# A change to a kernel

A Trainium2 kernel in raw Bass. Each change is traced through the code before it is run; then its result is given, and at the end why.

## The inputs

From the reference program:

~~~python
kernel_name = 'mk_cond_resid_d2_seqx_r8_3fe478'
~~~

The reference program's inputs, by name, type and shape:

~~~text
x: float32 [8, 128, 128]
itok_B_0_8: int32 [8]
itok_B_0_2: int32 [8]
L0_cond_W1: float32 [10, 128, 32]
L0_cond_b1: float32 [10, 32]
L0_cond_W2: float32 [10, 32, 128]
L0_cond_b2: float32 [10, 128]
L0_cond_gamma: float32 [10, 128]
L0_cond_beta: float32 [10, 128]
L1_cond_expert_wi: float32 [4, 128, 512]
L1_cond_expert_wo: float32 [4, 512, 128]
L1_cond_share_wi: float32 [3, 128, 512]
L1_cond_share_wo: float32 [3, 512, 128]
L1_cond_gate_vecs: float32 [3, 4]
L1_cond_gate_w1: float32 [512, 128]
L1_cond_gate_w2: float32 [128, 4]
~~~

## The kernel

This version passes the check below.

~~~python
from contextlib import ExitStack
import concourse.bass as bass
from concourse import mybir
def conditional_residual_mlps(
    nc: bass.Bass,
    x: bass.AP,
    language: bass.AP,
    kind: bass.AP,
    W1: bass.AP,
    b1: bass.AP,
    W2: bass.AP,
    b2: bass.AP,
    gamma: bass.AP,
    beta: bass.AP,
    expert_wi: bass.AP,
    expert_wo: bass.AP,
    share_wi: bass.AP,
    share_wo: bass.AP,
    gate_vecs: bass.AP,
    gate_w1: bass.AP,
    gate_w2: bass.AP,
    out: bass.AP,
):
    f32 = mybir.dt.float32
    f32r = mybir.dt.float32r
    i32 = mybir.dt.int32
    ALU = mybir.AluOpType
    ACT = mybir.ActivationFunctionType
    AX = mybir.AxisListType
    B, S, D = x.shape
    L, _, A = W1.shape
    E, _, F = expert_wi.shape
    SH = share_wi.shape[0]
    T = gate_vecs.shape[0]
    G = SH + 1
    P = 128
    HB = P // A
    NH = B // HB
    HT = HB * S
    FC = F // P
    M = SH + E
    EPS = 1e-5
    assert S == P and D == P and HT == 512 and E == T + 1 and NH == 2 and FC == 4
    ORDER = [[0, 1, 2, 3, 4, 5, 6], [3, 4, 5, 6, 0, 1, 2]]
    RUNS = [(h, m) for h in range(NH) for m in ORDER[h]]
    UNITS = [(r, c) for r in range(len(RUNS)) for c in range(FC)]
    LAST = len(RUNS) - 1
    HALF_RUNS = M
    WARM, WARM_A, WARM_B = 8, 2, 4
    NBUF = 3
    AHEAD = NBUF - 1
    PAIR = 2
    PAIRS = B // PAIR
    EARLY = 2
    FIRST = (LAST - EARLY) * FC - 3
    GATES = [HALF_RUNS * FC + 3, (LAST - EARLY + 1) * FC + 1]
    RESULTS = [8, 10, 12, 14]
    ctx = ExitStack()
    with ctx:
        def sb(name, shape, dt=f32):
            return ctx.enter_context(nc.sbuf_tensor(name, shape, dt))
        def sem(name):
            return ctx.enter_context(nc.semaphore(name))
        x_in = sb("x_in", [P, B, D])
        lang_p = sb("lang_p", [P, B], i32)
        kind_p = sb("kind_p", [P, B], i32)
        W1s = sb("W1s", [P, B, A])
        W2s = sb("W2s", [P, NH, D])
        b1_l = sb("b1_l", [L, HB, A])
        par_l = sb("par_l", [L, 3, D])
        gv = sb("gv", [P, T, E])
        gw1 = sb("gw1", [P, G, D])
        gw2 = sb("gw2", [P, G])
        w_raw = sb("w_raw", [P, 2, M, F])
        ident = sb("ident", [P, P])
        ones = sb("ones", [P, P])
        lang_no = sb("lang_no", [L, 1])
        one = sb("one", [1, 2])
        lang_f = sb("lang_f", [L, B])
        onehot = sb("onehot", [L, B])
        cols_c = sb("cols_c", [P, 3, B])
        warm = sb("warm", [P, HT], mybir.dt.bfloat16)
        xT = sb("xT", [P, B * S])
        hbd = sb("hbd", [P, NH, HT])
        xT_beta = sb("xT_beta", [P, B * S])
        z = sb("z", [P, B, D])
        stats = sb("stats", [P, B, 6])
        mv = sb("mv", [P, B, 2])
        minus_half = sb("minus_half", [P, PAIR])
        ve = sb("ve", [P, B])
        rstd = sb("rstd", [P, B])
        x1T = sb("x1T", [P, B * S])
        x1h = sb("x1h", [P, B * S], f32r)
        x1l = sb("x1l", [P, B * S], f32r)
        wh = sb("wh", [P, 2, M, F], f32r)
        wl = sb("wl", [P, 2, M, F], f32r)
        hh = sb("hh", [P, NBUF, HT], f32r)
        hl = sb("hl", [P, NBUF, HT], f32r)
        first_h = sb("first_h", [P, EARLY, FC * HB])
        first_out = sb("first_out", [P, EARLY, HB])
        mix = sb("mix", [P, G, B * S])
        gq = sb("gq", [P, T, E])
        gm = sb("gm", [P, T])
        gs = sb("gs", [P, T])
        kind_f = sb("kind_f", [P, B])
        wt = sb("wt", [P, 2, T, B])
        wexp = sb("wexp", [P, E, B])
        gprod = sb("gprod", [P, NH, HB, G])
        gmax = sb("gmax", [P, NH, HB])
        ge = sb("ge", [P, NH, HB, G])
        gsum = sb("gsum", [P, NH, HB])
        grec = sb("grec", [P, NH, HB])
        g = sb("g", [P, NH, HB, G])
        prod = sb("prod", [P, G, S])
        prod2 = sb("prod2", [P, G // 2, S])
        prod1 = sb("prod1", [P, S])
        comb = sb("comb", [P, B, S])
        o_sb = sb("o_sb", [P, B, D])
        bank = [ctx.enter_context(nc.psum_tensor(f"bank{n}", [P, 512], f32)) for n in range(8)]
        h_ps = bank[0:NBUF]
        b1_ps = bank[1]
        cols_ps = bank[0]
        acc = bank[3:5]
        xt_ps = bank[5]
        w1_ps = bank[6]
        y_ps = [bank[7], bank[5]]
        zt_ps = [bank[1:3], [bank[6], bank[5]]]
        gh_ps = bank[6]
        gl_ps = bank[7]
        t_ps = [bank[5], bank[7]]
        fh_ps = bank[6]
        fo_ps = fh_ps[:, EARLY * FC * HB:]
        s_lang, s_kind, s_b1in, s_par, s_gv, s_gate = (
            sem(n) for n in ("s_lang", "s_kind", "s_b1in", "s_par", "s_gv", "s_gate"))
        s_x = [sem(f"s_x_half{h}") for h in range(NH)]
        s_w1 = [sem(f"s_w1_half{h}") for h in range(NH)]
        s_w2 = [sem(f"s_w2_half{h}") for h in range(NH)]
        s_wi = [sem(f"s_wi{m}") for m in range(M)]
        s_wo = [sem(f"s_wo{m}") for m in range(M)]
        s_ident = sem("s_ident")
        s_gb = sem("s_gb")
        s_ones = sem("s_ones")
        s_langno = sem("s_langno")
        s_zero = sem("s_zero")
        s_onehot = sem("s_onehot")
        s_warm = sem("s_warm")
        s_one = sem("s_one")
        s_cols = sem("s_cols")
        s_colsc = sem("s_colsc")
        s_xt = sem("s_xt")
        s_xtc = sem("s_xtc")
        s_h0 = sem("s_h0")
        s_h0a = [sem(f"s_h0a{h}") for h in range(NH)]
        s_y = sem("s_y")
        s_xb = sem("s_xb")
        s_stat = sem("s_stat")
        s_mv = sem("s_mv")
        s_rstd = sem("s_rstd")
        s_z = sem("s_z")
        s_zt = sem("s_zt")
        s_x1 = sem("s_x1")
        s_x1h = sem("s_x1h")
        s_fm, s_fh, s_fo, s_foc = (sem(n) for n in ("s_fm", "s_fh", "s_fo", "s_foc"))
        s_x1l = sem("s_x1l")
        s_wh = [sem(f"s_wh{m}") for m in range(M)]
        s_wl = [sem(f"s_wl{m}") for m in range(M)]
        s_mm1 = sem("s_mm1")
        s_hh = sem("s_hh")
        s_hl = sem("s_hl")
        s_mm2 = sem("s_mm2")
        s_out = sem("s_out")
        s_gvq = sem("s_gvq")
        s_gve = sem("s_gve")
        s_gvp = sem("s_gvp")
        s_wexp = sem("s_wexp")
        s_ga = sem("s_ga")
        s_gp = sem("s_gp")
        s_gl = sem("s_gl")
        s_gd = sem("s_gd")
        s_ge = sem("s_ge")
        s_g = sem("s_g")
        s_comb = sem("s_comb")
        s_ot = sem("s_ot")
        s_o = sem("s_o")
        s_store = sem("s_store")
        s_part = sem("s_part")
        s_dve = sem("s_dve")
        s_pool = sem("s_pool")
        def half(h):
            return slice(h * HB, (h + 1) * HB)
        def cols(h):
            return slice(h * HT, (h + 1) * HT)
        def seq(b):
            return slice(b * S, (b + 1) * S)
        def pair(n):
            return slice(n * PAIR * S, (n + 1) * PAIR * S)
        def on_all(row):
            return row.rearrange("(a b) -> a b", a=1).to_broadcast([P, B])
        READS = [1 if m < SH else HB for _, m in RUNS]
        READS[LAST] = HB
        def reads_until(r):
            return sum(READS[:r + 1])
        block = ctx.enter_context(nc.Block())
        def load_adapters(engine, h, js):
            langs = [engine.value_load(lang_p[0:1, h * HB + j:h * HB + j + 1], min_val=0, max_val=L - 1) for j in js]
            for j, lang in zip(js, langs):
                engine.dma_start(W1s[:, h * HB + j, :],
                                 W1[bass.ds(lang, 1), :, :].rearrange("l d a -> (l d) a")).then_inc(s_w1[h], 16)
            for j, lang in zip(js, langs):
                engine.dma_start(W2s[A * j:A * j + A, h, :],
                                 W2[bass.ds(lang, 1), :, :].rearrange("l a d -> (l a) d")).then_inc(s_w2[h], 16)
        @block.sync
        def _(sp):
            sp.dma_start(lang_p[:, :], on_all(language)).then_inc(s_lang, 16)
            sp.dma_start(x_in[:, half(0), :], x[half(0), :, :].rearrange("b s d -> s b d")).then_inc(s_x[0], 16)
            def load_wi(m):
                src = share_wi[m, :, :] if m < SH else expert_wi[m - SH, :, :]
                sp.dma_start(w_raw[:, 0, m, :], src).then_inc(s_wi[m], 16)
            def load_wo(m):
                src = share_wo[m, :, :] if m < SH else expert_wo[m - SH, :, :]
                sp.dma_start(w_raw[:, 1, m, :].rearrange("p (c d) -> p c d", d=D),
                             src.rearrange("(c p) d -> p c d", p=P)).then_inc(s_wo[m], 16)
            load_wi(0)
            sp.wait_ge(s_lang, 16)
            load_adapters(sp, 0, (0, 1))
            sp.dma_start(x_in[:, half(1), :], x[half(1), :, :].rearrange("b s d -> s b d")).then_inc(s_x[1], 16)
            load_wo(0)
            load_wi(1)
            load_wo(1)
            load_adapters(sp, 1, range(HB))
            for m in range(2, M):
                load_wi(m)
                load_wo(m)
            sp.dma_start(gw1[:, :, :], gate_w1.rearrange("(i p) d -> p i d", p=P)).then_inc(s_gate, 16)
            sp.dma_start(gw2[:, :], gate_w2).then_inc(s_gate, 16)
            for n in range(PAIRS):
                b = slice(n * PAIR, (n + 1) * PAIR)
                sp.wait_ge(s_o, PAIR * (n + 1))
                sp.dma_start(out[b, :, :].rearrange("b s d -> s b d"), o_sb[:, b, :]).then_inc(s_store, 16)
            sp.wait_ge(s_store, 16 * PAIRS)
        @block.gpsimd
        def _(pool):
            chain = [0]
            def link(ins):
                chain[0] += 1
                ins.then_inc(s_pool, 1)
                pool.wait_ge(s_pool, chain[0])
            nc.gpsimd.iota(lang_no[:, :], pattern=[[0, 1]], base=0, channel_multiplier=1,
                           allow_small_or_imprecise_dtypes=True).then_inc(s_langno, 1)
            link(nc.gpsimd.memset(ident[:, :], 0.0))
            nc.gpsimd.affine_select(out=ident[:, :], in_=ident[:, :], compare_op=ALU.not_equal, fill=1.0,
                                    base=0, pattern=[[-1, P]], channel_multiplier=1).then_inc(s_ident, 1)
            pool.dma_start(par_l[:, 1, :], gamma).then_inc(s_gb, 16)
            pool.dma_start(par_l[:, 2, :], beta).then_inc(s_gb, 16)
            pool.dma_start(gv[:, :, :].rearrange("p t e -> p (t e)"),
                           gate_vecs.rearrange("(o t) e -> o (t e)", o=1).to_broadcast([P, T * E])).then_inc(s_gv, 16)
            pool.dma_start(kind_p[:, :], on_all(kind)).then_inc(s_kind, 16)
            link(nc.gpsimd.memset(minus_half[:, :], -0.5))
            def inverse_deviation(n):
                pool.wait_ge(s_mv, PAIR * (n + 1))
                b = slice(n * PAIR, (n + 1) * PAIR)
                link(nc.gpsimd.tensor_scalar(ve[:, b], mv[:, b, 1], EPS, None, ALU.add))
                nc.gpsimd.tensor_tensor(rstd[:, b], ve[:, b], minus_half[:, :], ALU.pow).then_inc(s_rstd, 1)
            def weights_low(m):
                for k in range(2):
                    pool.wait_ge(s_wh[m], k + 1)
                    nc.gpsimd.tensor_tensor(wl[:, k, m, :], w_raw[:, k, m, :], wh[:, k, m, :].bitcast(f32),
                                            ALU.subtract).then_inc(s_wl[m], 1)
            inverse_deviation(0)
            inverse_deviation(1)
            weights_low(1)
            weights_low(2)
            inverse_deviation(2)
            inverse_deviation(3)
            pool.wait_ge(s_kind, 16)
            link(nc.gpsimd.tensor_copy(kind_f[:, :], kind_p[:, :]))
            pool.wait_ge(s_gvp, 1)
            for k in range(2):
                for t in range(T):
                    dst = wexp[:, E - 1 if k else 0, :] if t == (T - 1) * k else wt[:, k, t, :]
                    link(nc.gpsimd.tensor_scalar(dst, kind_f[:, :], float(t), gq[:, t, t + k:t + k + 1],
                                                 ALU.is_equal, ALU.mult))
            nc.gpsimd.tensor_tensor(wexp[:, 1:E - 1, :], wt[:, 0, 1:T, :], wt[:, 1, 0:T - 1, :],
                                    ALU.add).then_inc(s_wexp, 1)
            for m in range(SH, M):
                weights_low(m)
            pool.wait_ge(s_g, 1)
            for b in range(HB):
                link(nc.gpsimd.tensor_tensor(prod[:, :, :], mix[:, :, seq(b)],
                                             g[:, 0, b, :].unsqueeze(2).to_broadcast([P, G, S]), ALU.mult))
                link(nc.gpsimd.tensor_tensor(prod2[:, :, :], prod[:, 0:2, :], prod[:, 2:4, :], ALU.add))
                link(nc.gpsimd.tensor_tensor(prod1[:, :], prod2[:, 0, :], prod2[:, 1, :], ALU.add))
                nc.gpsimd.tensor_tensor(comb[:, b, :], prod1[:, :], x1T[:, seq(b)], ALU.add).then_inc(s_comb, 1)
            pool.wait_ge(s_g, 2)
            b = B - 1
            link(nc.gpsimd.tensor_tensor(prod[:, 0:2, :], mix[:, 0:2, seq(b)],
                                         g[:, 1, HB - 1, 0:2].unsqueeze(2).to_broadcast([P, 2, S]), ALU.mult))
            link(nc.gpsimd.tensor_tensor(prod1[:, :], prod[:, 0, :], prod[:, 1, :], ALU.add))
            link(nc.gpsimd.tensor_tensor(prod2[:, 0, :], prod1[:, :], x1T[:, seq(b)], ALU.add))
            pool.wait_ge(s_out, reads_until(LAST - 1))
            link(nc.gpsimd.tensor_tensor(prod[:, 2, :], mix[:, 2, seq(b)],
                                         g[:, 1, HB - 1, 2:3].to_broadcast([P, S]), ALU.mult))
            nc.gpsimd.tensor_tensor(comb[:, b, :], prod2[:, 0, :], prod[:, 2, :], ALU.add).then_inc(s_part, 1)
        @block.scalar
        def _(act):
            act.dma_start(b1_l[:, :, :], b1.rearrange("l (r a) -> l r a", r=1).to_broadcast([L, HB, A])).then_inc(s_b1in, 16)
            act.dma_start(par_l[:, 0, :], b2).then_inc(s_par, 16)
            act.wait_ge(s_one, 1)
            nc.scalar.activation(one[:, 1:2], one[:, 0:1], ACT.Exp)
            act.wait_ge(s_lang, 16)
            load_adapters(act, 0, (2, 3))
            def add_beta(h):
                act.wait_ge(s_colsc, 2)
                act.wait_ge(s_xtc, h + 1)
                for b in range(h * HB, (h + 1) * HB):
                    nc.scalar.activation(xT_beta[:, seq(b)], xT[:, seq(b)], ACT.Identity,
                                         bias=cols_c[:, 2, b:b + 1]).then_inc(s_xb, 1)
            def adapter_relu(h, js):
                act.wait_ge(s_h0, h + 1)
                act.wait_ge(s_colsc, 1)
                act.wait_ge(s_zero, 1)
                for j in js:
                    rows = slice(A * j, A * j + A)
                    nc.scalar.activation(hbd[rows, h, seq(j)], w1_ps[rows, seq(j)], ACT.Relu,
                                         bias=cols_c[rows, 0, h * HB + j:h * HB + j + 1]).then_inc(s_h0a[h], 1)
            def x1_high(n):
                act.wait_ge(s_x1, n + 1)
                nc.scalar.activation(x1h[:, pair(n)], x1T[:, pair(n)], ACT.Copy).then_inc(s_x1h, 1)
            def weights_high(m, k):
                act.wait_ge((s_wi, s_wo)[k][m], 16)
                nc.scalar.activation(wh[:, k, m, :], w_raw[:, k, m, :], ACT.Copy).then_inc(s_wh[m], 1)
            def hidden_high(u):
                act.wait_ge(s_mm1, u + 1)
                if u >= NBUF:
                    act.wait_ge(s_mm2, u - NBUF + 1)
                nc.scalar.activation(hh[:, u % NBUF, :], h_ps[u % NBUF][:, :], ACT.Relu).then_inc(s_hh, 1)
            def shared_output(r):
                h, m = RUNS[r]
                act.wait_ge(s_mm2, (r + 1) * FC)
                act.wait_ge(s_out, reads_until(r - 1)) if r else None
                nc.scalar.activation(mix[:, 1 + m, cols(h)], acc[r % 2][:, :], ACT.Copy).then_inc(s_out, 1)
            def gate_exp(h):
                act.wait_ge(s_gd, h + 1)
                nc.scalar.activation(ge[:, h, :, :], ge[:, h, :, :], ACT.Exp).then_inc(s_ge, 1)
            def first_relu():
                act.wait_ge(s_fm, 1)
                nc.scalar.activation(first_h[:, :, :].rearrange("p k n -> p (k n)"), fh_ps[:, 0:EARLY * FC * HB],
                                     ACT.Relu).then_inc(s_fh, 1)
            def first_output():
                act.wait_ge(s_fo, 1)
                nc.scalar.activation(first_out[:, :, :].rearrange("p k n -> p (k n)"), fo_ps[:, 0:EARLY * HB],
                                     ACT.Copy).then_inc(s_foc, 1)
            def result(b):
                act.wait_ge(s_ot, b + 1)
                nc.scalar.activation(o_sb[:, b, :], t_ps[b % 2][:, 0:S], ACT.Copy).then_inc(s_o, 1)
            weights_high(0, 0)
            adapter_relu(0, (0, 1))
            add_beta(0)
            weights_high(0, 1)
            act.wait_ge(s_gvq, 1)
            nc.scalar.activation(gq[:, :, :], gq[:, :, :], ACT.Exp).then_inc(s_gve, 1)
            act.wait_ge(s_xt, 2)
            nc.scalar.activation(xT[:, cols(1)], xt_ps[:, :], ACT.Copy).then_inc(s_xtc, 1)
            weights_high(1, 0)
            add_beta(1)
            weights_high(1, 1)
            x1_high(0)
            x1_high(1)
            for u, (r, c) in enumerate(UNITS):
                hidden_high(u)
                if u in (2, 3):
                    adapter_relu(1, (2 * u - 4, 2 * u - 3))
                if u in (16, 17):
                    x1_high(u - 14)
                if r < M - 2 and c in (0, 1):
                    weights_high(r + 2, c)
                if c == 2 and r and RUNS[r - 1][1] < SH:
                    shared_output(r - 1)
                for h in range(NH):
                    if u == GATES[h] + 3:
                        gate_exp(h)
                if u - AHEAD - GATES[0] in RESULTS:
                    result(RESULTS.index(u - AHEAD - GATES[0]))
                if u == FIRST + 2:
                    first_relu()
                if u == FIRST + 5:
                    first_output()
            for b in range(HB, B):
                result(b)
        @block.vector
        def _(dve):
            chain = [0]
            def link(ins):
                chain[0] += 1
                ins.then_inc(s_dve, 1)
                dve.wait_ge(s_dve, chain[0])
            nc.vector.memset(warm[:, :], 0.0).then_inc(s_warm, 1)
            nc.vector.memset(one[:, 0:1], 1.0).then_inc(s_one, 1)
            nc.vector.memset(hbd[:, :, :], 0.0).then_inc(s_zero, 1)
            nc.vector.memset(ones[:, :], 1.0).then_inc(s_ones, 1)
            dve.wait_ge(s_lang, 16)
            link(nc.vector.tensor_copy(lang_f[:, :], lang_p[0:L, :]))
            dve.wait_ge(s_langno, 1)
            nc.vector.tensor_scalar(onehot[:, :], lang_f[:, :], lang_no[:, :], None, ALU.is_equal).then_inc(s_onehot, 1)
            def adapter_relu(h, js):
                dve.wait_ge(s_h0, h + 1)
                dve.wait_ge(s_zero, 1)
                for j in js:
                    rows = slice(A * j, A * j + A)
                    nc.vector.tensor_scalar(hbd[rows, h, seq(j)], w1_ps[rows, seq(j)],
                                            cols_c[rows, 0, h * HB + j:h * HB + j + 1], 0.0, ALU.add,
                                            ALU.max).then_inc(s_h0a[h], 1)
            def norm_stats(n):
                h = n // 2
                dve.wait_ge(s_y, h + 1)
                for b in range(n * PAIR, (n + 1) * PAIR):
                    nc.vector.bn_stats(stats[:, b, :], y_ps[h][:, seq(b - h * HB)]).then_inc(s_stat, 1)
                for b in range(n * PAIR, (n + 1) * PAIR):
                    dve.wait_ge(s_stat, b + 1)
                    nc.vector.bn_aggr(mv[:, b, :], stats[:, b, :]).then_inc(s_mv, 1)
            def norm_apply(n):
                h = n // 2
                dve.wait_ge(s_rstd, n + 1)
                for b in range(n * PAIR, (n + 1) * PAIR):
                    dve.wait_ge(s_mv, b + 1)
                    nc.vector.tensor_scalar(z[:, b, :], y_ps[h][:, seq(b - h * HB)], mv[:, b, 0:1], rstd[:, b:b + 1],
                                            ALU.subtract, ALU.mult).then_inc(s_z, 1)
            def x1_transposed(n):
                h, k = divmod(n, 2)
                dve.wait_ge(s_zt, n + 1)
                dve.wait_ge(s_xb, PAIR * (n + 1))
                for i in range(PAIR):
                    b = n * PAIR + i
                    ins = nc.vector.scalar_tensor_tensor(out=x1T[:, seq(b)], in0=zt_ps[h][k][:, seq(i)],
                                                         scalar=cols_c[:, 1, b:b + 1], in1=xT_beta[:, seq(b)],
                                                         op0=ALU.mult, op1=ALU.add)
                ins.then_inc(s_x1, 1)
            def x1_low(n):
                dve.wait_ge(s_x1h, n + 1)
                nc.vector.tensor_tensor(x1l[:, pair(n)], x1T[:, pair(n)], x1h[:, pair(n)].bitcast(f32),
                                        ALU.subtract).then_inc(s_x1l, 1)
            def weights_low(m, k):
                dve.wait_ge(s_wh[m], k + 1)
                nc.vector.tensor_tensor(wl[:, k, m, :], w_raw[:, k, m, :], wh[:, k, m, :].bitcast(f32),
                                        ALU.subtract).then_inc(s_wl[m], 1)
            def hidden_low(u):
                dve.wait_ge(s_hh, u + 1)
                nc.vector.scalar_tensor_tensor(out=hl[:, u % NBUF, :], in0=h_ps[u % NBUF][:, :], scalar=0.0,
                                               in1=hh[:, u % NBUF, :].bitcast(f32), op0=ALU.max,
                                               op1=ALU.subtract).then_inc(s_hl, 1)
            def expert_output(r, j):
                h, m = RUNS[r]
                b = h * HB + j
                dst, src, w = mix[:, 0, seq(b)], acc[r % 2][:, seq(j)], wexp[:, m - SH, b:b + 1]
                if j == 0:
                    dve.wait_ge(s_mm2, (r + 1) * FC)
                    dve.wait_ge(s_out, reads_until(r - 1)) if r else None
                if m == SH:
                    dve.wait_ge(s_wexp, 1)
                    nc.vector.tensor_scalar(dst, src, w, None, ALU.mult).then_inc(s_out, 1)
                else:
                    nc.vector.scalar_tensor_tensor(out=dst, in0=src, scalar=w, in1=dst, op0=ALU.mult,
                                                   op1=ALU.add).then_inc(s_out, 1)
            def gate_products(h):
                dve.wait_ge(s_ga, h + 1)
                nc.vector.scalar_tensor_tensor(out=gprod[:, h, :, :],
                                               in0=gh_ps[:, 0:HB].unsqueeze(2).to_broadcast([P, HB, G]), scalar=0.0,
                                               in1=gw2[:, :].unsqueeze(1).to_broadcast([P, HB, G]), op0=ALU.max,
                                               op1=ALU.mult).then_inc(s_gp, 1)
            def gate_shift(h):
                dve.wait_ge(s_gl, h + 1)
                logits = gl_ps[:, 0:HB * G].rearrange("p (b g) -> p b g", g=G)
                link(nc.vector.tensor_reduce(gmax[:, h, :], logits, AX.X, ALU.max))
                nc.vector.tensor_tensor(ge[:, h, :, :], logits, gmax[:, h, :].unsqueeze(2).to_broadcast([P, HB, G]),
                                        ALU.subtract).then_inc(s_gd, 1)
            def gate_weights(h):
                dve.wait_ge(s_ge, h + 1)
                link(nc.vector.tensor_reduce(gsum[:, h, :], ge[:, h, :, :], AX.X, ALU.add))
                link(nc.vector.reciprocal(grec[:, h, :], gsum[:, h, :]))
                nc.vector.tensor_tensor(g[:, h, :, :], ge[:, h, :, :], grec[:, h, :].unsqueeze(2).to_broadcast([P, HB, G]),
                                        ALU.mult).then_inc(s_g, 1)
                dve.wait_ge(s_g, h + 1)
            def mixture_term(i, bs, src=None):
                for b in bs:
                    h, j = divmod(b, HB)
                    ins = nc.vector.scalar_tensor_tensor(
                        out=comb[:, b, :], in0=mix[:, i, seq(b)] if src is None else src[:, seq(j)],
                        scalar=g[:, h, j, i:i + 1], in1=comb[:, b, :] if i else x1T[:, seq(b)],
                        op0=ALU.mult, op1=ALU.add)
                    if i == G - 1:
                        ins.then_inc(s_comb, 1)
                if i < G - 1:
                    link(ins)
            dve.wait_ge(s_cols, 1)
            nc.vector.tensor_copy(cols_c[:, 0, :], b1_ps[:, 0:B]).then_inc(s_colsc, 1)
            dve.wait_ge(s_xt, 1)
            nc.vector.tensor_copy(xT[:, cols(0)], xt_ps[:, :]).then_inc(s_xtc, 1)
            weights_low(0, 0)
            dve.wait_ge(s_colsc, 1)
            adapter_relu(0, (2, 3))
            dve.wait_ge(s_cols, 2)
            nc.vector.tensor_copy(cols_c[:, 1:3, :].rearrange("p n b -> p (n b)"),
                                  cols_ps[:, 0:2 * B]).then_inc(s_colsc, 1)
            dve.wait_ge(s_gv, 16)
            link(nc.vector.tensor_scalar(gv[:, :, :], gv[:, :, :], 10.0, None, ALU.mult))
            link(nc.vector.tensor_reduce(gm[:, :], gv[:, :, :], AX.X, ALU.max))
            nc.vector.tensor_tensor(gq[:, :, :], gv[:, :, :], gm[:, :].unsqueeze(2).to_broadcast([P, T, E]),
                                    ALU.subtract).then_inc(s_gvq, 1)
            norm_stats(0)
            norm_stats(1)
            dve.wait_ge(s_colsc, 2)
            norm_apply(0)
            norm_apply(1)
            x1_transposed(0)
            x1_transposed(1)
            x1_low(0)
            x1_low(1)
            weights_low(0, 1)
            for u, (r, c) in enumerate(UNITS):
                hidden_low(u)
                if u in (7, 8):
                    norm_stats(u - 5)
                if u in (10, 11):
                    norm_apply(u - 8)
                if u in (14, 15):
                    x1_transposed(u - 12)
                if u in (17, 18):
                    x1_low(u - 15)
                if u == 6:
                    dve.wait_ge(s_gve, 1)
                    link(nc.vector.tensor_reduce(gs[:, :], gq[:, :, :], AX.X, ALU.add))
                    link(nc.vector.reciprocal(gm[:, :], gs[:, :]))
                    nc.vector.tensor_tensor(gq[:, :, :], gq[:, :, :], gm[:, :].unsqueeze(2).to_broadcast([P, T, E]),
                                            ALU.mult).then_inc(s_gvp, 1)
                if r and RUNS[r - 1][1] >= SH and c in (1, 2):
                    for j in (2 * c - 2, 2 * c - 1):
                        expert_output(r - 1, j)
                for h in range(NH):
                    if u == GATES[h] + 2:
                        gate_products(h)
                        gate_shift(h)
                    if u == GATES[h] + 3:
                        gate_weights(h)
                if u == GATES[1] + 4:
                    mixture_term(0, range(HB, B - 1))
                if u == GATES[1] + 5:
                    mixture_term(1, range(HB, B - 1))
            dve.wait_ge(s_out, reads_until(LAST - 1))
            mixture_term(2, range(HB, B - 1))
            dve.wait_ge(s_mm2, len(UNITS))
            mixture_term(G - 1, range(HB, B - 1), acc[LAST % 2])
            dve.wait_ge(s_part, 1)
            mixture_term(G - 1, (B - 1,), acc[LAST % 2])
        @block.tensor
        def _(pe):
            def transpose_x(h):
                pe.wait_ge(s_x[h], 16)
                if h:
                    pe.wait_ge(s_xtc, h)
                for j in range(HB):
                    mm = nc.tensor.transpose(xt_ps[:, seq(j)], x_in[:, h * HB + j, :], ident[:, :])
                mm.then_inc(s_xt, 1)
            def adapter_in(h):
                pe.wait_ge(s_xtc, h + 1)
                pe.wait_ge(s_w1[h], 16 * HB)
                if h:
                    pe.wait_ge(s_h0a[h - 1], HB)
                nc.tensor.matmul(w1_ps[:, :], W1s[:, half(h), :], xT[:, cols(h)],
                                 start=True, stop=True).then_inc(s_h0, 1)
            def residual(h):
                if h:
                    pe.wait_ge(s_xtc, NH)
                nc.tensor.matmul(y_ps[h][:, :], ident[:, :], x_in[:, half(h), :], start=True, stop=False,
                                 skip_group_check=True)
                for j in range(HB):
                    nc.tensor.matmul(y_ps[h][:, seq(j)], onehot[:, h * HB + j:h * HB + j + 1].to_broadcast([L, P]),
                                     par_l[:, 0, :], start=False, stop=False, skip_group_check=True)
            def adapter_out(h):
                pe.wait_ge(s_w2[h], 16 * HB)
                pe.wait_ge(s_h0a[h], HB)
                for j in range(HB):
                    mm = nc.tensor.matmul(y_ps[h][:, seq(j)], hbd[:, h, seq(j)], W2s[:, h, :],
                                          start=False, stop=(j == HB - 1), skip_group_check=True)
                mm.then_inc(s_y, 1)
            def transpose_z(n):
                h, k = divmod(n, 2)
                pe.wait_ge(s_z, PAIR * (n + 1))
                if n == 2:
                    pe.wait_ge(s_h0a[1], HB)
                for i in range(PAIR):
                    mm = nc.tensor.transpose(zt_ps[h][k][:, seq(i)], z[:, n * PAIR + i, :], ident[:, :])
                mm.then_inc(s_zt, 1)
            def first_product(u):
                r, c = UNITS[u]
                h, m = RUNS[r]
                if c == 0 and h == 0:
                    pe.wait_ge(s_wh[m], 1)
                    pe.wait_ge(s_wl[m], 1)
                if c == 0 and r == h * HALF_RUNS:
                    pe.wait_ge(s_x1h, 2 * (h + 1))
                if u >= NBUF:
                    pe.wait_ge(s_hl, u - NBUF + 1)
                dst, w = h_ps[u % NBUF][:, :], slice(c * P, (c + 1) * P)
                hi, lo = x1h[:, cols(h)], x1l[:, cols(h)]
                nc.tensor.matmul(dst, wh[:, 0, m, w], hi, start=True, stop=False)
                nc.tensor.matmul(dst, wl[:, 0, m, w], hi, start=False, stop=False)
                if c == 0 and r == h * HALF_RUNS:
                    pe.wait_ge(s_x1l, 2 * (h + 1))
                nc.tensor.matmul(dst, wh[:, 0, m, w], lo, start=False, stop=True).then_inc(s_mm1, 1)
            def second_product(u):
                r, c = UNITS[u]
                h, m = RUNS[r]
                dst, w = acc[r % 2][:, :], slice(c * P, (c + 1) * P)
                if c == 0 and h == 0:
                    pe.wait_ge(s_wh[m], 2)
                    pe.wait_ge(s_wl[m], 2)
                pe.wait_ge(s_hh, u + 1)
                if c == 0 and r >= 2:
                    pe.wait_ge(s_out, reads_until(r - 2))
                nc.tensor.matmul(dst, wh[:, 1, m, w], hh[:, u % NBUF, :], start=(c == 0), stop=False)
                nc.tensor.matmul(dst, wl[:, 1, m, w], hh[:, u % NBUF, :], start=False, stop=False)
                pe.wait_ge(s_hl, u + 1)
                nc.tensor.matmul(dst, wh[:, 1, m, w], hl[:, u % NBUF, :], start=False,
                                 stop=(c == FC - 1)).then_inc(s_mm2, 1)
            def first_tokens_in():
                for k in range(EARLY):
                    h, m = RUNS[LAST + 1 - EARLY + k]
                    for c in range(FC):
                        mm = nc.tensor.matmul(fh_ps[:, (k * FC + c) * HB:(k * FC + c + 1) * HB],
                                              w_raw[:, 0, m, c * P:(c + 1) * P], x1T[:, cols(h)][:, 0:HT:S],
                                              start=True, stop=True)
                mm.then_inc(s_fm, 1)
            def first_tokens_out():
                pe.wait_ge(s_fh, 1)
                for k in range(EARLY):
                    m = RUNS[LAST + 1 - EARLY + k][1]
                    for c in range(FC):
                        mm = nc.tensor.matmul(fo_ps[:, k * HB:(k + 1) * HB], w_raw[:, 1, m, c * P:(c + 1) * P],
                                              first_h[:, k, c * HB:(c + 1) * HB], start=(c == 0), stop=(c == FC - 1))
                mm.then_inc(s_fo, 1)
            def gate_hidden(h):
                early = {1 + m: k for k, (_, m) in enumerate(RUNS[LAST + 1 - EARLY:])} if h else {}
                for i in range(G):
                    v = first_out[:, early[i], :] if i in early else mix[:, i, cols(h)][:, 0:HT:S]
                    mm = nc.tensor.matmul(gh_ps[:, 0:HB], gw1[:, i, :], v, start=(i == 0), stop=(i == G - 1))
                mm.then_inc(s_ga, 1)
            def gate_logits(h):
                pe.wait_ge(s_gp, h + 1)
                nc.tensor.matmul(gl_ps[:, 0:HB * G], ones[:, :], gprod[:, h, :, :].rearrange("p b g -> p (b g)"),
                                 start=True, stop=True).then_inc(s_gl, 1)
            def transpose_result(b):
                pe.wait_ge(s_comb, b + 1)
                if b >= 2:
                    pe.wait_ge(s_o, b - 1)
                nc.tensor.transpose(t_ps[b % 2][:, 0:S], comb[:, b, :], ident[:, :]).then_inc(s_ot, 1)
            def keep_warm(n):
                for _ in range(n):
                    nc.tensor.matmul(acc[0][:, :], warm[:, 0:P], warm[:, :], start=True, stop=True)
            pe.wait_ge(s_warm, 1)
            keep_warm(WARM)
            pe.wait_ge(s_ident, 1)
            pe.wait_ge(s_onehot, 1)
            pe.wait_ge(s_b1in, 16)
            nc.tensor.matmul(b1_ps[:, 0:B], b1_l[:, :, :].rearrange("l r a -> l (r a)"), onehot[:, :],
                             start=True, stop=True).then_inc(s_cols, 1)
            transpose_x(0)
            pe.wait_ge(s_par, 16)
            residual(0)
            adapter_in(0)
            pe.wait_ge(s_gb, 32)
            for n in (1, 2):
                mm = nc.tensor.matmul(cols_ps[:, (n - 1) * B:n * B], par_l[:, n, :], onehot[:, :],
                                      start=True, stop=True)
            mm.then_inc(s_cols, 1)
            keep_warm(WARM_A)
            adapter_out(0)
            transpose_x(1)
            residual(1)
            keep_warm(WARM_B)
            transpose_z(0)
            transpose_z(1)
            for u in range(AHEAD):
                first_product(u)
            for u, (r, c) in enumerate(UNITS):
                if u + AHEAD < len(UNITS):
                    first_product(u + AHEAD)
                for h in range(NH):
                    if u == GATES[h] + 1:
                        gate_logits(h)
                second_product(u)
                if u == 0:
                    adapter_in(1)
                if u == 3:
                    adapter_out(1)
                if u == 12:
                    transpose_z(2)
                    transpose_z(3)
                for h in range(NH):
                    if u == GATES[h]:
                        pe.wait_ge(s_out, reads_until((HALF_RUNS - 1, LAST - EARLY)[h]))
                        if h:
                            pe.wait_ge(s_foc, 1)
                        else:
                            pe.wait_ge(s_gate, 32)
                            pe.wait_ge(s_ones, 1)
                        gate_hidden(h)
                if u - GATES[0] in RESULTS:
                    transpose_result(RESULTS.index(u - GATES[0]))
                if u == FIRST:
                    first_tokens_in()
                if u == FIRST + 3:
                    first_tokens_out()
            for b in range(HB, B):
                transpose_result(b)
_INS = ['x', 'itok_B_0_8', 'itok_B_0_2', 'L0_cond_W1', 'L0_cond_b1', 'L0_cond_W2', 'L0_cond_b2', 'L0_cond_gamma',
        'L0_cond_beta', 'L1_cond_expert_wi', 'L1_cond_expert_wo', 'L1_cond_share_wi', 'L1_cond_share_wo',
        'L1_cond_gate_vecs', 'L1_cond_gate_w1', 'L1_cond_gate_w2']
def kernel(**inputs):
    import numpy as _np
    import concourse.bacc as _bacc
    from concourse import mybir as _mybir
    from concourse.bass_utils import run_bass_kernel_spmd as _run
    nc = _bacc.Bacc("TRN2", target_bir_lowering=False, num_devices=1)
    arrays, args = {}, []
    for name in _INS:
        a = _np.ascontiguousarray(inputs[name])
        arrays[f"in_{name}_dram"] = a
        args.append(nc.dram_tensor(f"in_{name}_dram", a.shape, _mybir.dt.from_np(a.dtype), kind="ExternalInput").ap())
    shape = inputs['x'].shape
    args.append(nc.dram_tensor("out_0_dram", shape, _mybir.dt.from_np(_np.dtype('float32')),
                               kind="ExternalOutput").ap())
    conditional_residual_mlps(nc, *args)
    r = _run(nc, [arrays], core_ids=[0])
    return r.results[0]["out_0_dram"]
~~~

## The check

Each version is built for the chip and then run in the instruction-level simulator with its race detector on. The run must end, and the outputs must be finite and agree with the reference within bounds. A version can fail by a data race, a semaphore race, a deadlock, NaN or inf, wrong values, a read of memory that it has not written, or a refusal by the build. The simulator fills memory that was never written with NaN and refuses most reads of bytes that still belong to an earlier tile. The race detector takes semaphore waits and drains, with what follows from them, as order. Queue order serves between TensorE's matmuls and transposes, except in the row-tile case below; on another engine it does not order a compute instruction's write after an earlier compute instruction's read, whatever the distance. It also counts as data races, when nothing orders them, two engines on one PSUM bank and 32-partition quadrant, reads included; two matmuls from different row tiles of one tiling mode into one bank and quadrant; and two Pool instructions in which different Q7 cores both read or both write the same 16 partitions, the cores being counted from each operand's start partition. A wait on an engine's compute instruction covers its earlier compute instructions. Most reads of SBUF or PSUM bytes last written under another tensor's name are refused, padding included.

## Change 1, to the kernel above

~~~diff
--- before.py
+++ after.py
@@ -46,7 +46,7 @@
     UNITS = [(r, c) for r in range(len(RUNS)) for c in range(FC)]
     LAST = len(RUNS) - 1
     HALF_RUNS = M
-    WARM, WARM_A, WARM_B = 8, 2, 4
+    WARM, WARM_A, WARM_B = 8, 2, 0
     NBUF = 3
     AHEAD = NBUF - 1
     PAIR = 2
@@ -54,7 +54,9 @@
     EARLY = 2
     FIRST = (LAST - EARLY) * FC - 3
     GATES = [HALF_RUNS * FC + 3, (LAST - EARLY + 1) * FC + 1]
-    RESULTS = [8, 10, 12, 14]
+    LAST_BY_ACT = (HB, HB + 1)
+    MIXTURE_AT = [[(0, HB)], [(0, HB + 1), (0, HB + 2)], [(1, HB), (1, HB + 1)], [(1, HB + 2)]]
+    RESULTS = [10, 14]
     ctx = ExitStack()
     with ctx:
         def sb(name, shape, dt=f32):
@@ -115,6 +117,7 @@
         prod2 = sb("prod2", [P, G // 2, S])
         prod1 = sb("prod1", [P, S])
         comb = sb("comb", [P, B, S])
+        last = sb("last", [P, HB, S])
         o_sb = sb("o_sb", [P, B, D])
         bank = [ctx.enter_context(nc.psum_tensor(f"bank{n}", [P, 512], f32)) for n in range(8)]
         h_ps = bank[0:NBUF]
@@ -183,6 +186,7 @@
         s_ot = sem("s_ot")
         s_o = sem("s_o")
         s_store = sem("s_store")
+        s_last = sem("s_last")
         s_part = sem("s_part")
         s_dve = sem("s_dve")
         s_pool = sem("s_pool")
@@ -235,7 +239,7 @@
             sp.dma_start(gw2[:, :], gate_w2).then_inc(s_gate, 16)
             for n in range(PAIRS):
                 b = slice(n * PAIR, (n + 1) * PAIR)
-                sp.wait_ge(s_o, PAIR * (n + 1))
+                sp.wait_ge(s_o, n + 1)
                 sp.dma_start(out[b, :, :].rearrange("b s d -> s b d"), o_sb[:, b, :]).then_inc(s_store, 16)
             sp.wait_ge(s_store, 16 * PAIRS)
         @block.gpsimd
@@ -268,10 +272,8 @@
                                             ALU.subtract).then_inc(s_wl[m], 1)
             inverse_deviation(0)
             inverse_deviation(1)
-            weights_low(1)
-            weights_low(2)
-            inverse_deviation(2)
-            inverse_deviation(3)
+            for m in (1, 2, 3):
+                weights_low(m)
             pool.wait_ge(s_kind, 16)
             link(nc.gpsimd.tensor_copy(kind_f[:, :], kind_p[:, :]))
             pool.wait_ge(s_gvp, 1)
@@ -282,7 +284,9 @@
                                                  ALU.is_equal, ALU.mult))
             nc.gpsimd.tensor_tensor(wexp[:, 1:E - 1, :], wt[:, 0, 1:T, :], wt[:, 1, 0:T - 1, :],
                                     ALU.add).then_inc(s_wexp, 1)
-            for m in range(SH, M):
+            inverse_deviation(2)
+            inverse_deviation(3)
+            for m in range(4, M):
                 weights_low(m)
             pool.wait_ge(s_g, 1)
             for b in range(HB):
@@ -350,9 +354,13 @@
                 act.wait_ge(s_fo, 1)
                 nc.scalar.activation(first_out[:, :, :].rearrange("p k n -> p (k n)"), fo_ps[:, 0:EARLY * HB],
                                      ACT.Copy).then_inc(s_foc, 1)
-            def result(b):
-                act.wait_ge(s_ot, b + 1)
-                nc.scalar.activation(o_sb[:, b, :], t_ps[b % 2][:, 0:S], ACT.Copy).then_inc(s_o, 1)
+            def last_term(b):
+                nc.scalar.activation(last[:, b - HB, :], acc[LAST % 2][:, seq(b - HB)], ACT.Copy,
+                                     scale=g[:, 1, b - HB, G - 1:G]).then_inc(s_last, 1)
+            def result(n):
+                act.wait_ge(s_ot, n + 1)
+                nc.scalar.activation(o_sb[:, n * PAIR:(n + 1) * PAIR, :].rearrange("p b d -> p (b d)"),
+                                     t_ps[n % 2][:, 0:PAIR * S], ACT.Copy).then_inc(s_o, 1)
             weights_high(0, 0)
             adapter_relu(0, (0, 1))
             add_beta(0)
@@ -385,8 +393,11 @@
                     first_relu()
                 if u == FIRST + 5:
                     first_output()
-            for b in range(HB, B):
-                result(b)
+            act.wait_ge(s_g, 2)
+            act.wait_ge(s_mm2, len(UNITS))
+            for b in LAST_BY_ACT:
+                last_term(b)
+            result(2)
         @block.vector
         def _(dve):
             chain = [0]
@@ -480,19 +491,21 @@
                 nc.vector.tensor_tensor(g[:, h, :, :], ge[:, h, :, :], grec[:, h, :].unsqueeze(2).to_broadcast([P, HB, G]),
                                         ALU.mult).then_inc(s_g, 1)
                 dve.wait_ge(s_g, h + 1)
-            def mixture_term(i, bs, src=None):
-                for b in bs:
-                    h, j = divmod(b, HB)
-                    ins = nc.vector.scalar_tensor_tensor(
-                        out=comb[:, b, :], in0=mix[:, i, seq(b)] if src is None else src[:, seq(j)],
-                        scalar=g[:, h, j, i:i + 1], in1=comb[:, b, :] if i else x1T[:, seq(b)],
-                        op0=ALU.mult, op1=ALU.add)
-                    if i == G - 1:
-                        ins.then_inc(s_comb, 1)
-                if i < G - 1:
-                    link(ins)
-            dve.wait_ge(s_cols, 1)
-            nc.vector.tensor_copy(cols_c[:, 0, :], b1_ps[:, 0:B]).then_inc(s_colsc, 1)
+            done = {}
+            def mixture_term(i, b):
+                if b in done:
+                    dve.wait_ge(s_dve, done[b])
+                h, j = divmod(b, HB)
+                ins = nc.vector.scalar_tensor_tensor(
+                    out=comb[:, b, :], in0=mix[:, i, seq(b)] if i < G - 1 else acc[LAST % 2][:, seq(j)],
+                    scalar=g[:, h, j, i:i + 1], in1=comb[:, b, :] if i else x1T[:, seq(b)],
+                    op0=ALU.mult, op1=ALU.add)
+                if i == G - 1 or (i == G - 2 and b in LAST_BY_ACT):
+                    ins.then_inc(s_comb, 1)
+                else:
+                    chain[0] += 1
+                    ins.then_inc(s_dve, 1)
+                    done[b] = chain[0]
             dve.wait_ge(s_xt, 1)
             nc.vector.tensor_copy(xT[:, cols(0)], xt_ps[:, :]).then_inc(s_xtc, 1)
             weights_low(0, 0)
@@ -526,7 +539,7 @@
                     x1_transposed(u - 12)
                 if u in (17, 18):
                     x1_low(u - 15)
-                if u == 6:
+                if u == 5:
                     dve.wait_ge(s_gve, 1)
                     link(nc.vector.tensor_reduce(gs[:, :], gq[:, :, :], AX.X, ALU.add))
                     link(nc.vector.reciprocal(gm[:, :], gs[:, :]))
@@ -541,16 +554,20 @@
                         gate_shift(h)
                     if u == GATES[h] + 3:
                         gate_weights(h)
-                if u == GATES[1] + 4:
-                    mixture_term(0, range(HB, B - 1))
-                if u == GATES[1] + 5:
-                    mixture_term(1, range(HB, B - 1))
+                if u >= GATES[1] + 3:
+                    for i, b in MIXTURE_AT[u - GATES[1] - 3]:
+                        mixture_term(i, b)
             dve.wait_ge(s_out, reads_until(LAST - 1))
-            mixture_term(2, range(HB, B - 1))
+            for b in range(HB, B - 1):
+                mixture_term(2, b)
             dve.wait_ge(s_mm2, len(UNITS))
-            mixture_term(G - 1, range(HB, B - 1), acc[LAST % 2])
             dve.wait_ge(s_part, 1)
-            mixture_term(G - 1, (B - 1,), acc[LAST % 2])
+            for b in range(HB + 2, B):
+                mixture_term(G - 1, b)
+            dve.wait_ge(s_ot, PAIRS)
+            dve.wait_ge(s_o, PAIRS - 1)
+            nc.vector.tensor_copy(o_sb[:, B - PAIR:B, :].rearrange("p b d -> p (b d)"),
+                                  t_ps[1][:, 0:PAIR * S]).then_inc(s_o, 1)
         @block.tensor
         def _(pe):
             def transpose_x(h):
@@ -648,11 +665,19 @@
                 pe.wait_ge(s_gp, h + 1)
                 nc.tensor.matmul(gl_ps[:, 0:HB * G], ones[:, :], gprod[:, h, :, :].rearrange("p b g -> p (b g)"),
                                  start=True, stop=True).then_inc(s_gl, 1)
-            def transpose_result(b):
-                pe.wait_ge(s_comb, b + 1)
-                if b >= 2:
-                    pe.wait_ge(s_o, b - 1)
-                nc.tensor.transpose(t_ps[b % 2][:, 0:S], comb[:, b, :], ident[:, :]).then_inc(s_ot, 1)
+            def transpose_result(n):
+                if n >= 2:
+                    pe.wait_ge(s_o, n - 1)
+                for i in range(PAIR):
+                    b, dst = n * PAIR + i, t_ps[n % 2][:, seq(i)]
+                    pe.wait_ge(s_comb, b + 1)
+                    if b in LAST_BY_ACT:
+                        nc.tensor.matmul(dst, comb[:, b, :], ident[:, :], start=True, stop=False)
+                        pe.wait_ge(s_last, b - HB + 1)
+                        mm = nc.tensor.matmul(dst, last[:, b - HB, :], ident[:, :], start=False, stop=True)
+                    else:
+                        mm = nc.tensor.transpose(dst, comb[:, b, :], ident[:, :])
+                mm.then_inc(s_ot, 1)
             def keep_warm(n):
                 for _ in range(n):
                     nc.tensor.matmul(acc[0][:, :], warm[:, 0:P], warm[:, :], start=True, stop=True)
@@ -710,8 +735,8 @@
                     first_tokens_in()
                 if u == FIRST + 3:
                     first_tokens_out()
-            for b in range(HB, B):
-                transpose_result(b)
+            for n in range(PAIRS // 2, PAIRS):
+                transpose_result(n)
 _INS = ['x', 'itok_B_0_8', 'itok_B_0_2', 'L0_cond_W1', 'L0_cond_b1', 'L0_cond_W2', 'L0_cond_b2', 'L0_cond_gamma',
         'L0_cond_beta', 'L1_cond_expert_wi', 'L1_cond_expert_wo', 'L1_cond_share_wi', 'L1_cond_share_wo',
         'L1_cond_gate_vecs', 'L1_cond_gate_w1', 'L1_cond_gate_w2']
~~~

### Trace

1. Hunks in order.
 - `WARM_B` goes from 4 to 0: fewer dummy matmuls into `acc[0]` (bank 3).
 - `LAST_BY_ACT`, `MIXTURE_AT` and `RESULTS = [10, 14]` alter schedule constants.
 - New SBUF tensor `last` [128, 4, 128] f32, 2 KiB per partition; new semaphore `s_last`.
 - The store loop waits `s_o` at `n + 1`.
 - Pool: `weights_low(3)` moves forward; `inverse_deviation(2)` and `(3)` move behind `wexp`.
 - ACT: `last_term` reads `acc[LAST % 2]` into `last`; `result(n)` copies pairs from `t_ps`; a new tail.
 - DVE: `mixture_term` is rewritten for one `b`, with `done`. The same hunk ends by deleting `dve.wait_ge(s_cols, 1)` and the copy of `b1_ps` into `cols_c[:, 0, :]` with `.then_inc(s_colsc, 1)`.
 - DVE: the `gq` work moves to `u == 5`; the mixture terms are scheduled per `b`; a new tail copies the last pair.
 - PE: `transpose_result(n)` works by pairs, with accumulating matmuls for b = 4 and 5; the final loop runs over n = 2, 3.

2. Constants. `E = T + 1`, and the pool's `prod[:, 2:4, :]` fixes G = 4, so SH = 3. `HALF_RUNS * FC` with two orders of seven gives M = 7 and E = 4. There are 14 runs, so LAST = 13 and 56 units. GATES[0] = 31; GATES[1] = (13 - 2 + 1) * 4 + 1 = 49. `MIXTURE_AT[u - 52]` is indexed for u = 52..55, that is 0..3, and the list has four entries. `RESULTS` puts PE's pair transposes at u = 41 and 45 and ACT's results at u = 43 and 47. All indices are in range.

3. `WARM_B = 0`: does anything depend on those matmuls? `keep_warm` increments nothing and `acc[0]` is next written with `start=(c == 0)`. No consumer is lost; closed.

4. Removed DVE block: who now increments `s_colsc` and writes `cols_c[:, 0, :]`? In the original, two places increment it: the deleted `tensor_copy(cols_c[:, 0, :], b1_ps[:, 0:B]).then_inc(s_colsc, 1)` and the later `tensor_copy(cols_c[:, 1:3, :]..., cols_ps[:, 0:2 * B]).then_inc(s_colsc, 1)`. None of the added lines names `cols_c`, `b1_ps` or `s_colsc`. So one increment remains, and `cols_c[:, 0, :]` has no writer.

5. DVE from the start with the new stream. Four memsets; `wait_ge(s_lang, 16)`, met by SP's first DMA; `lang_f` and `onehot`. Then `wait_ge(s_xt, 1)` and the copy of `xt_ps`. Then `weights_low(0, 0)`, waiting `s_wh[0]` at 1, which ACT's `weights_high(0, 0)` supplies. Then `dve.wait_ge(s_colsc, 1)`. The value there is 0. The only remaining increment sits on DVE's own queue, after `adapter_relu(0, (2, 3))` and `dve.wait_ge(s_cols, 2)`. The queue is in order, so DVE cannot get past its own wait.

6. Can DVE reach that point at all? `s_xt` needs PE: warm matmuls on `s_warm`, the wait on `s_ident` (Pool), `s_onehot` (DVE, earlier), `s_b1in` (ACT DMA), the `b1_ps` matmul, then `transpose_x(0)` on `s_x[0]`. All are supplied. ACT's `act.wait_ge(s_one, 1)` is met by a DVE memset, and `s_wi[0]` by `load_wi(0)`. So the stop at `s_colsc` is reached.

7. The other engines. ACT's `adapter_relu(0, (0, 1))` waits `s_h0` at 1, then `act.wait_ge(s_colsc, 1)`: the same stop. PE runs `residual(0)`, `adapter_in(0)`, the two `cols_ps` matmuls and `keep_warm(WARM_A)`, then `adapter_out(0)` waits `s_h0a[0]` at 4. Those four increments come from the stopped ACT and DVE. Pool's `inverse_deviation(0)` waits `s_mv` at 2, which DVE never gives. SP finishes its loads and waits `s_o` at 1. No engine can move.

8. Could an earlier race or unwritten read come first? The reads of `cols_c[:, 0, ...]` lie behind the `s_colsc` waits, so the unwritten bytes are never read. Removing `dve.wait_ge(s_cols, 1)` leaves no `b1_ps` reader in DVE. Up to the stop, `xT` is copied after `s_xt`, and bank 5 is not rewritten until `transpose_x(1)`, which lies behind the blocked `adapter_out(0)`. `wl[:, 0, 0]` follows `s_wh[0]`. Nothing fails before the stop.

9. Pool order: does `inverse_deviation(2)` after `wexp` make a cycle? Its new predecessors need `s_gvp`, given by DVE at u = 5, and `s_wh` for m = 1..3, given by ACT through u = 5 (r = 1, c = 1 for m = 3). DVE needs `s_rstd` at 3 only at u = 10 and `s_mv` is produced at u = 7. For `hidden_low(5)` PE needs up to run 1's weights: `s_wl[1]` is early in Pool. No new cycle.

10. `s_comb` counts: Pool gives 4; DVE's term 2 for b = 4, 5 gives 5 and 6; term 3 for b = 6, 7 gives 7 and 8. PE's `b + 1` waits match. `mixture_term(i, b)` waits `done[b]` before re-reading `comb`. For b = 7 Pool writes `comb`, covered by `s_part`. `s_o`: ACT gives 3, and DVE's fourth follows `s_o` at 3. The store's `n + 1` fits the pair copies.

11. Tail, would bank 4 be safe? `LAST % 2` is 1, so `acc[1]` is bank 4. ACT's `last_term(4)` and `(5)` read it after `s_mm2` reaches 56 and `s_g` 2. DVE's `mixture_term(G - 1, 6)` reads it after `s_mm2` 56 and `s_part` 1. DVE has no wait on `s_last` before that read, and ACT none on DVE's last reads. The Trainium skill's PSUM page counts two different engines on one bank and quadrant as a collision, reads against reads included. So a second fault exists, a bank conflict, but only at the end of the program.

12. Operands of the new instructions: `last` is SBUF f32, written by ACT before PE waits `s_last`; the matmul against `ident` gives `comb.T`, with `start=True` then `start=False` on the same columns. No fault closes the build here.

13. Weighing. The lost `s_colsc` increment stops ACT and DVE near the start on every schedule, and PE, Pool and SP follow. The unordered reads of bank 4 come only after all 56 units and are never reached. The forecast is a deadlock at `dve.wait_ge(s_colsc, 1)`.

Verdict before the run: it deadlocks (chance of passing: 2 in 100).

### Result

The version deadlocked.

~~~text
DeadlockException: Deadlock detected!
simulate(): machine quiescent with 32 timeline(s) still parked — deadlock:
  core 0 I-163: parked on SemWait { wait: SyncWait { sync_type: semaphore, id: 186, ant_name: Some("s_o"), wait_mode: sem_ge_imm, wait_value: Some(1), wait_reg: None }, receive_overhead_ns: 0 }
  core 0 I-186: parked on SemWait { wait: SyncWait { sync_type: semaphore, id: 144, ant_name: Some("s_mv"), wait_mode: sem_ge_imm, wait_value: Some(2), wait_reg: None }, receive_overhead_ns: 35 }
  core 0 I-323: parked on SemWait { wait: SyncWait { sync_type: semaphore, id: 135, ant_name: Some("s_colsc"), wait_mode: sem_ge_imm, wait_value: Some(1), wait_reg: None }, receive_overhead_ns: 4 }
  core 0 I-600: parked on SemWait { wait: SyncWait { sync_type: semaphore, id: 135, ant_name: Some("s_colsc"), wait_mode: sem_ge_imm, wait_value: Some(1), wait_reg: None }, receive_overhead_ns: 11 }
[cut]
~~~

## Trying a fix

Step 4 found the deleted `b1_ps` copy. I-323 and I-600 park on `s_colsc` at 1, as steps 5 and 7 say; I-186 (`s_mv`, 2) and I-163 (`s_o`, 1) follow. The list is cut. Step 11's bank 4 reads need a wait too.

~~~diff
--- before.py
+++ after.py
@@ -507,4 +507,6 @@
                     ins.then_inc(s_dve, 1)
                     done[b] = chain[0]
+            dve.wait_ge(s_cols, 1)
+            nc.vector.tensor_copy(cols_c[:, 0, :], b1_ps[:, 0:B]).then_inc(s_colsc, 1)
             dve.wait_ge(s_xt, 1)
             nc.vector.tensor_copy(xT[:, cols(0)], xt_ps[:, :]).then_inc(s_xtc, 1)
@@ -563,4 +565,5 @@
             dve.wait_ge(s_mm2, len(UNITS))
             dve.wait_ge(s_part, 1)
+            dve.wait_ge(s_last, len(LAST_BY_ACT))
             for b in range(HB + 2, B):
                 mixture_term(G - 1, b)
~~~

The restored copy writes `cols_c[:, 0, :]` and gives the first `s_colsc` increment, so both ReLU parts proceed. The wait for `s_last` at 2 puts DVE's bank 4 reads after both ACT reads. ACT needs only `s_g` at 2 and `s_mm2` at 56 there, both given earlier, so no cycle arises. The remaining risk is the never-run tail: pair copies, mixed `s_o` and `s_comb` counts, and the scaled ACT copy. Their recount finds no fault. Chance of passing: 90 in 100.

The patched version passed the check.

The pass confirms that the kernel ends with right values and no race found, the new tail included; it was not run on a chip. The patch cures both faults. No run tested the `s_last` wait alone, so its need rests on the bank rule. It gives up overlap between ACT's two scaled copies and DVE's last two terms, since both read `acc[LAST % 2]`. No other place needs mending.

## Why change 1 failed

The deciding rule comes from the code: a wait cannot be met when its only increment follows it on the same in-order queue. Before the change the bias copy stood ahead of that wait and gave the first `s_colsc` increment. A chip would hang too, since the semaphore can never reach 1. Bank 4 was safe before, as DVE alone read the last run's `acc[LAST % 2]`.

The trace in hindsight. The forecast of the deadlock was right. Steps 4 and 5 decided it; step 7 foretold the stops that the message lists.

Step 11 named a second fault, two engines reading bank 4 with no order. The failing run never reached that place, and the patched version has the order, so the fault itself was never run. The pass of the patched version fits steps 9 and 10.

To carry over. When a change to a raw Bass kernel removes statements, also beside a helper that it rewrites, recount for each lost `then_inc` the remaining increments against every wait, and see whether an increment that a wait needs can come only after that wait, as when it sits behind it on an in-order queue.
